# A change to a kernel

A Trainium2 kernel in raw Bass. Each change is traced through the code before it is run; then its result is given, and at the end why.

## The inputs

From the reference program:

~~~python
kernel_name = 'mk_perceiver_d4_seqx_r4_d2d5de'
~~~

The reference program's inputs, by name, type and shape:

~~~text
x: float32 [1, 128, 256]
ctx_768: float32 [1, 12544, 192]
mask_BxS2_bk0: bool [1, 12544]
L0_xattn_W_q: float32 [256, 512]
L0_xattn_W_k: float32 [192, 512]
L0_xattn_W_v: float32 [192, 512]
L0_xattn_W_o: float32 [512, 256]
L0_xattn_b_o: float32 [256]
L0_attn_Wq: float32 [256, 256]
L0_attn_bq: float32 [256]
L0_attn_Wk: float32 [256, 256]
L0_attn_bk: float32 [256]
L0_attn_Wv: float32 [256, 256]
L0_attn_bv: float32 [256]
L0_attn_Wo: float32 [256, 256]
L0_attn_bo: float32 [256]
L0_ffn_router_w: float32 [256, 8]
L0_ffn_gate_w: float32 [8, 256, 256]
L0_ffn_up_w: float32 [8, 256, 256]
L0_ffn_down_w: float32 [8, 256, 256]
L0_ffn_shared_gate_w: float32 [256, 512]
L0_ffn_shared_up_w: float32 [256, 512]
L0_ffn_shared_down_w: float32 [512, 256]
L1_xattn_w_q: float32 [256, 1024]
L1_xattn_w_kv: float32 [192, 2048]
L1_xattn_w_out: float32 [1024, 256]
L1_xattn_b_out: float32 [256]
L1_attn_Wq: float32 [256, 256]
L1_attn_bq: float32 [256]
L1_attn_Wk: float32 [256, 256]
L1_attn_bk: float32 [256]
L1_attn_Wv: float32 [256, 256]
L1_attn_bv: float32 [256]
L1_attn_Wo: float32 [256, 256]
L1_attn_bo: float32 [256]
L1_ffn_router_w: float32 [32, 256]
L1_ffn_expert_weights: float32 [32, 256, 256]
L2_xattn_Wq: float32 [256, 256]
L2_xattn_bq: float32 [256]
L2_xattn_Wk: float32 [192, 256]
L2_xattn_bk: float32 [256]
L2_xattn_Wv: float32 [192, 256]
L2_xattn_bv: float32 [256]
L2_xattn_Wo: float32 [256, 256]
L2_xattn_bo: float32 [256]
L2_attn_Wq: float32 [256, 256]
L2_attn_Wk: float32 [256, 256]
L2_attn_Wv: float32 [256, 256]
L2_attn_Wo: float32 [256, 256]
L2_attn_sep_gate: float32 []
L2_attn_align_gate: float32 []
L2_attn_coh_gate: float32 []
L2_ffn_router_w: float32 [64, 256]
L2_ffn_w_gate: float32 [64, 256, 192]
L2_ffn_w_up: float32 [64, 256, 192]
L2_ffn_w_down: float32 [64, 192, 256]
L2_ffn_ws_gate_up: float32 [256, 384]
L2_ffn_ws_down: float32 [192, 256]
L3_xattn_wq: float32 [256, 256]
L3_xattn_bq: float32 [256]
L3_xattn_wk: float32 [192, 256]
L3_xattn_bk: float32 [256]
L3_xattn_wv: float32 [192, 256]
L3_xattn_bv: float32 [256]
L3_xattn_wo: float32 [256, 256]
L3_xattn_bo: float32 [256]
L3_attn_W_qkv: float32 [256, 768]
L3_attn_b_qkv: float32 [768]
L3_attn_W_out: float32 [256, 256]
L3_attn_b_out: float32 [256]
L3_attn_rel_bias: float32 [513, 16]
L3_ffn_w1: float32 [8, 256, 128]
L3_ffn_b1: float32 [8, 128]
L3_ffn_w2: float32 [8, 128, 256]
L3_ffn_b2: float32 [8, 256]
L3_ffn_centroids: float32 [8, 256]
L3_ffn_w_route: float32 [8, 256]
~~~

## The kernel

This version passes the check below. Parts that the changes do not touch are left out, as marked.

~~~python
from contextlib import ExitStack
import concourse.bass as bass
from concourse import mybir
ALU = mybir.AluOpType
ACT = mybir.ActivationFunctionType
AX_X = mybir.AxisListType.X
F32 = mybir.dt.float32
BF16 = mybir.dt.bfloat16
U8 = mybir.dt.uint8
U32 = mybir.dt.uint32
RMAX = bass.bass_isa.ReduceOp.max
P = 128
D = 256
DC = D // P
C = 192
CB = C - P
KEYS = 12544
TILES = KEYS // P
G = 7
GROUPS = TILES // G
BODY = 2 * G
ITERS = GROUPS // 2
HG = 8
QC = HG * P
BANK = 512
GK = G * P
S_A, S_D, S_B, S_C, S_R, S_ONE, S_L = 0, 128, 256, 384, 512, 704, 706
S_W = S_L + C
S_P1 = 256
BIAS_HI, BIAS_LO = 64, 96
NEG = -1.7e38
NEG_ATTN = -1e30
CLAMP = 10000.0
MAX_REL = 256
EPS = 1e-5
RING = 4
XH = [8, 16, 16, 16]
XD = [64, 64, 16, 16]
SWEEPS = [1, 2]
SWEEP0 = [0, 1]
WH = 16
WP = WH // 2
VW = 2 * WH + 2
UNITS = 2 * TILES
UBODY = 2 * BODY
LEAD = 3
SLOTS = 4
PROJ = 15
AH = [8, 2, 16, 16]
AD = [32, 128, 16, 16]
AS = [8, 1, 16, 16]
ASCALE = [32 ** -0.5, 0.25, 0.25, 0.25]
NE = [10, 16, 65, 8]
NE0 = [sum(NE[:i]) for i in range(5)]
FW = [256, 0, 192, 0]
LAYERS = 4
def sweep_loop(eng, body, peel_first, peel_last):
    lo, hi = int(peel_first), ITERS - int(peel_last)
    for it in range(lo):
        body(it)
    with eng.Fori(lo, hi) as it:
        body(it)
    for it in range(hi, ITERS):
        body(it)
def wait_count(eng, sem, count):
    if isinstance(count, int) and count <= 0:
        return
    eng.wait_ge(sem, count)
def build(nc, io, out, stages=12):
    with ExitStack() as ctx:
        def sb(name, shape, dt=F32):
            return ctx.enter_context(nc.sbuf_tensor(name, shape, dt))
        named = {}
        def sem(name):
            if name not in named:
                named[name] = ctx.enter_context(nc.semaphore(name))
            return named[name]
        ps = ctx.enter_context(nc.psum_tensor("ps", [P, 8, BANK], F32))
        psf = ps[:].rearrange("p b n -> p (b n)")
        def bank(b, n=1):
            return psf[:, b * BANK:(b + n) * BANK]
        kst = nc.dram_tensor("keys_T", [2, 2, GROUPS, D, GK], BF16, kind="Internal").ap()
        vst = nc.dram_tensor("values", [2, GROUPS, P, G * WH * VW], BF16, kind="Internal").ap()
        stream = nc.dram_tensor("ctx_stream", [GROUPS, P, G, S_W], BF16, kind="Internal").ap()
# ... lines 85 to 99 left out
        ctx_in = o_rows[:].rearrange("p h c -> p (h c)")[:, 0:2 * G * C].rearrange("p (b g c) -> p b g c", b=2, g=G)
        sregion = sb("stream_region", [P, 2 * G * (S_W + S_P1)], BF16)
        sbuf2 = sregion[:, 0:2 * G * S_W].rearrange("p (b g w) -> p b g w", b=2, g=G)
# ... lines 103 to 111 left out
        WKW = 16 * (C + 1)
# ... lines 113 to 134 left out
        p32 = sb("p32", [P, SLOTS, QC])
        runmax = p32[:, 0:2]
        parts = sb("p_parts", [P, 2, SLOTS, QC], BF16)
        phi, plo = parts[:, 0], parts[:, 1]
# ... lines 139 to 191 left out
        PIECES = [(qh_a, S_A), (ql_a, S_A), (qh_a, S_C), (q_bb, S_B), (q_d2, S_D)]
        in_landed = [sem("ctx_in_landed0"), sem("ctx_in_landed1")]
        stream_out = [sem("stream_written0"), sem("stream_written1")]
# ... lines 195 to 202 left out
        XW_DMAS = [5, 5, 2, 2]
        AW_DMAS = [4, 4, 4, 4]
# ... lines 205 to 207 left out
        block = ctx.enter_context(nc.Block())
        def plain_wait(eng, s, count):
            if isinstance(count, int):
                if count > 0:
                    eng.wait_ge(s, count)
                return
            count = eng.snap(count)
            eng.wait_ge(s, count)
            eng.sem_inc(sem("waits_passed"), 1)
        ctx_rows = io["ctx"].rearrange("(p t) c -> p t c", t=TILES)
        layers = (stages + 2) // 3
        def has(kind, layer):
            return 3 * layer + kind < stages
# ... lines 221 to 246 left out
        CONSTS_ALL = 16 * len(consts)
        EARLY = 2
        def load_xw(sp, L):
            h, d = XH[L], XD[L]
            inner = h * d if L < 2 else WP * P
            sp.dma_start(xwq[:, :, 0:inner], io[f"x{L}_wq"].rearrange("(c p) n -> p c n", p=P)).then_inc(xw_landed, 16)
            if L >= 2:
                sp.dma_start(xwo2, io[f"x{L}_wo"].rearrange("(c p) n -> p c n", p=P)).then_inc(xw_landed, 16)
                return
            sp.dma_start(xwk[0:d, 0:h, :], io[f"x{L}_wkT"]).then_inc(xw_landed, 16)
            sp.dma_start(xwva[:, 0:inner], io[f"x{L}_wv"][0:P, :]).then_inc(xw_landed, 16)
            sp.dma_start(xwvb[:, 0:inner], io[f"x{L}_wv"][P:C, :]).then_inc(xw_landed, 16)
            sp.dma_start(xwo[0:d, 0:h, :], io[f"x{L}_wo"].rearrange("(h d) n -> d h n", d=d)).then_inc(xw_landed, 16)
        def load_aw(sp, L):
            for j, n in enumerate("qkvo"):
                sp.dma_start(aw[:, :, j * D:(j + 1) * D],
                             io[f"a{L}_w{n}"].rearrange("(c p) n -> p c n", p=P)).then_inc(aw_landed, 16)
        def ring_parts(L, e):
            if L == 0:
                f = FW[0]
                if e < 8:
                    g, u, d = io["L0_ffn_gate_w"][e], io["L0_ffn_up_w"][e], io["L0_ffn_down_w"][e]
                else:
                    o = (e - 8) * f
                    g, u = io["L0_ffn_shared_gate_w"][:, o:o + f], io["L0_ffn_shared_up_w"][:, o:o + f]
                    d = io["L0_ffn_shared_down_w"][o:o + f, :]
                return g, u, d
            if L == 2:
                return (io["L2_ffn_w_gate"][e], io["L2_ffn_w_up"][e], io["L2_ffn_w_down"][e])
        def gu_view(slot, f):
            return ring[:, slot, 0:2 * DC * f].rearrange("p (c n) -> p c n", c=DC)
        def dn_view(slot, f):
            return ring[0:f // 2, slot, 1024:1024 + 2 * D].rearrange("p (c n) -> p c n", c=2)
        RING_DMAS = [3, 2, 3, 2]
        def ring_slot_at(L, e):
            return (NE0[L] + e) % RING
        def landed_before(slot, L):
            n = 0
            for l in range(L):
                n += 16 * RING_DMAS[l] * len([e for e in range(NE[l]) if (NE0[l] + e) % RING == slot])
            return n
        def landed_at(L, e):
            slot = (NE0[L] + e) % RING
            k = len([i for i in range(e + 1) if (NE0[L] + i) % RING == slot])
            return landed_before(slot, L) + 16 * RING_DMAS[L] * k
# ... lines 292 to 317 left out
        def load_ring2_loop(sp):
            with sp.Fori(1, 16) as it:
                for j in range(RING):
                    slot = (NE0[2] + j) % RING
                    s = ring_landed[slot]
                    f = FW[2]
                    plain_wait(sp, sem("ring_used"), it * RING + (NE0[2] + j - RING + 1))
                    v = gu_view(slot, f)
                    e = it * RING + j
                    sp.dma_start(v[:, :, 0:f], io["L2_ffn_w_gate"][bass.ds(e, 1)].rearrange(
                        "o (c p) n -> p (o c) n", p=P)).then_inc(s, 16)
                    sp.dma_start(v[:, :, f:2 * f], io["L2_ffn_w_up"][bass.ds(e, 1)].rearrange(
                        "o (c p) n -> p (o c) n", p=P)).then_inc(s, 16)
                    sp.dma_start(dn_view(slot, f), io["L2_ffn_w_down"][bass.ds(e, 1)].rearrange(
                        "o (c p) n -> p (o c) n", p=f // 2)).then_inc(s, 16)
        @block.sync
        def _(sp):
            for d, s in consts[:EARLY]:
                sp.dma_start(d, s).then_inc(sem("early_landed"), 16)
            def ctx_load(g, b):
                sp.dma_start(ctx_in[:, b], ctx_rows[:, bass.ds(g * G, G), :]).then_inc(in_landed[b], 16)
            def ctx_store(it, b):
                plain_wait(sp, sem("dve_split"), it * 2 + b + 1)
                plain_wait(sp, sem("pool_split"), (it * 2 + b + 1) * 3)
                sp.dma_start(stream[bass.ds(it * 2 + b, 1)].rearrange("o p g w -> p (o g) w"),
                             sbuf2[:, b]).then_inc(stream_out[b], 16)
            ctx_load(0, 0)
            ctx_load(1, 1)
            sp.dma_start(qf_a[:], io["kv23"][0:P, :]).then_inc(sem("kv_weights_landed"), 16)
            sp.dma_start(qf_b[0:CB + 1, :], io["kv23"][P:C + 1, :]).then_inc(sem("kv_weights_landed"), 16)
            load_xw(sp, 0)
            load_aw(sp, 0)
            for d, s in consts[EARLY:]:
                sp.dma_start(d, s).then_inc(const_landed, 16)
            for e in range(RING):
                load_ring(sp, 0, e)
            def kv_store(it, b):
                g = it * 2 + b
                plain_wait(sp, sem("proj_lo"), g * PROJ + 8)
                for l in range(2):
                    for hl in range(2):
                        sp.dma_start(kst[l, hl, bass.ds(g, 1)].rearrange("o (m p) n -> p (o m) n", p=P),
                                     kstage[:, 2 * l:2 * l + 2, hl, :]).then_inc(sem("keys_written"), 16)
                plain_wait(sp, sem("proj_lo"), g * PROJ + PROJ)
                for l in range(2):
                    sp.dma_start(vst[l, bass.ds(g, 1)].rearrange("o p n -> p (o n)"),
                                 vstage[:, l].rearrange("p g h w -> p (g h w)")
                                 ).then_inc(sem("values_written"), 16)
# ... lines 366 to 373 left out
            for b in range(2):
                sp.wait_ge(stream_out[b], 16 * ITERS)
            sp.wait_ge(sem("keys_written"), 64 * GROUPS)
            sp.wait_ge(sem("values_written"), 32 * GROUPS)
            for L in range(layers):
                if L >= 2:
                    l = L - 2
                    def k_load(g, b):
                        for j, hl in enumerate((0, 1, 0)):
                            sp.dma_start(kbuf[32 * j:32 * j + 32, b],
                                         kst[l, hl, bass.ds(g, 1)].rearrange("o (j r) n -> r (o j) n", r=32)
                                         ).then_inc(k_landed[b], 16)
                    def max_k_loads(it):
                        for b in range(2):
                            if isinstance(it, int):
                                sp.wait_ge(sem("attn_done"), L)
                            else:
                                plain_wait(sp, sem("low_max_scores"), it * UBODY + (UNITS * l + 2 * G * (b - 1)))
                            k_load(it * 2 + b, b)
                    def kv_loads(it):
                        for b in range(2):
                            if isinstance(it, int):
                                sp.wait_ge(sem("low_max_scores"), UNITS * (l + 1) - 2 * G * (1 - b))
                            else:
                                plain_wait(sp, sem("low_pv_done"), it * UBODY + (UNITS * l + 2 * G * (b - 1)))
                            k_load(it * 2 + b, b)
                            sp.dma_start(vbuf[:, b].rearrange("p g h w -> p (g h w)"),
                                         vst[l, bass.ds(it * 2 + b, 1)].rearrange("o p n -> p (o n)")
                                         ).then_inc(v_landed[b], 16)
                    sweep_loop(sp, max_k_loads, True, False)
                    sweep_loop(sp, kv_loads, True, False)
                for s in range(SWEEPS[L] if L < 2 else 0):
                    n = SWEEP0[L] + s
                    def max_loads(it):
                        for b in range(2):
                            g = it * 2 + b
                            plain_wait(sp, sem("max_scores_ready"), it * BODY + (TILES * n + G * (b - 1)))
                            sp.dma_start(sbuf1[:, b], stream[bass.ds(g, 1), :, :, 0:S_P1].rearrange(
                                "o p g w -> p (o g) w")).then_inc(p1_landed[b], 16)
                    def pv_loads(it):
                        for b in range(2):
                            g = it * 2 + b
                            if isinstance(it, int) and it == 0 and s == 0 and L > 0:
                                sp.wait_ge(sem("attn_done"), L)
                            plain_wait(sp, sem("pv_done"), it * BODY + (TILES * n + G * (b - 1)))
                            sp.dma_start(sbuf2[:, b], stream[bass.ds(g, 1)].rearrange(
                                "o p g w -> p (o g) w")).then_inc(p2_landed[b], 16)
# ... lines 421 to 446 left out
        def _(pool):
            g = nc.gpsimd
            chain = [0]
            def link(ins):
                chain[0] += 1
                ins.then_inc(sem("pool_chain"), 1)
                pool.wait_ge(sem("pool_chain"), chain[0])
            link(g.memset(ident[:], 0.0))
            link(g.affine_select(out=ident[:], in_=ident[:], compare_op=ALU.not_equal, fill=1.0, base=0,
# ... lines 456 to 460 left out
            link(g.memset(sbuf2[CB:P, :, :, S_D:S_D + P], 0.0))
            link(g.memset(sbuf2[BIAS_HI:BIAS_HI + 1, :, :, S_D:S_D + P], 1.0))
            link(g.memset(sbuf2[BIAS_LO:BIAS_LO + 1, :, :, S_D:S_D + P], 1.0))
            g.memset(sbuf2[:, :, :, S_ONE:S_ONE + 2], 1.0).then_inc(sem("consts_made"), 1)
            pool.wait_ge(sem("consts_made"), 1)
            pool.wait_ge(sem("keep_ready"), 1)
            link(g.partition_all_reduce(alive[:], any_keep[:], P, RMAX))
            g.memset(nan1[:], 0.0).then_inc(sem("alive_ready"), 1)
            pool.wait_ge(sem("alive_ready"), 1)
            def rows(it):
                for b in range(2):
                    n = it * 2 + b
                    plain_wait(pool, in_landed[b], (it + 1) * 16)
                    plain_wait(pool, stream_out[b], it * 16)
                    plain_wait(pool, sem("proj_psum"), (n - 1) * PROJ)
                    g.tensor_copy(sbuf2[:, b, :, S_R:S_R + C], ctx_in[:, b]).then_inc(sem("pool_split"), 1)
                    pool.wait_ge(sem("pool_split"), n * 3 + 1)
                    g.tensor_tensor(sbuf2[:, b, :, S_L:S_L + C], ctx_in[:, b], sbuf2[:, b, :, S_R:S_R + C],
                                    ALU.subtract).then_inc(sem("pool_split"), 1)
                    plain_wait(pool, sem("act_split"), (n + 1) * 2)
                    g.tensor_copy(sbuf2[0:CB, b, :, S_D:S_D + P], sbuf2[0:CB, b, :, S_B:S_B + P]
                                  ).then_inc(sem("pool_split"), 1)
            sweep_loop(pool, rows, True, False)
            H2 = P // 2
            for w in windows:
                link(g.memset(w[:], 0.0))
            for w in (win_causal, win_band):
                link(g.affine_select(out=w[:], in_=w[:], compare_op=ALU.is_ge, fill=NEG_ATTN, base=0,
                                     pattern=[[-1, P]], channel_multiplier=1))
            link(g.memset(win_block[0:H2, H2:P], NEG_ATTN))
            link(g.memset(win_block[H2:P, 0:H2], NEG_ATTN))
            link(g.memset(win_causal[H2:P, 0:H2], NEG_ATTN))
            g.affine_select(out=win_band[:], in_=win_band[:], compare_op=ALU.is_ge, fill=NEG_ATTN, base=H2 - 1,
                            pattern=[[1, P]], channel_multiplier=-1).then_inc(sem("windows_ready"), 1)
            pool.wait_ge(sem("windows_ready"), 1)
            def low_pool(L):
                l = L - 2
                pool.wait_ge(sem("attn_done"), L)
                g.memset(kbuf[96:P], 1.0).then_inc(sem("key_ones"), 1)
                pool.wait_ge(sem("key_ones"), l + 1)
                if L == 2:
                    pool.wait_ge(sem("low_max_merged"), 1)
                else:
                    pool.wait_ge(sem("low_max_taken"), UNITS * (l + 1))
                g.partition_all_reduce(maxl, p32[:, 0:2].rearrange("p a n -> p (a n)"), P, RMAX
                                       ).then_inc(sem("low_max_ready"), 1)
                pool.wait_ge(sem("low_max_ready"), l + 1)
                base = UNITS * l
                def units(it):
                    for u in range(UBODY):
                        at = it * UBODY + (base + u)
                        if L == 2:
                            pool.wait_ge(sem("low_hi_ready"), at + 1)
                            g.tensor_tensor(plo[:, u % SLOTS], p32[:, u % SLOTS], phi[:, u % SLOTS], ALU.subtract
                                            ).then_inc(sem("low_lo_ready"), 1)
                        else:
                            plain_wait(pool, sem("low_exp_ready"), at + 1)
                            plain_wait(pool, sem("low_pv_done"), at + (1 - SLOTS))
                            g.tensor_copy(phi[:, u % SLOTS], p32[:, u % SLOTS]).then_inc(sem("low_hi_ready"), 1)
                sweep_loop(pool, units, False, False)
                if L == 2:
                    pool.wait_ge(sem("nan_local"), 1)
                    g.partition_all_reduce(nana[:], nan1[:], P, RMAX).then_inc(sem("nan_ready"), 1)
            for L in range(layers):
                for s in range(SWEEPS[L] if L < 2 else 0):
                    n = SWEEP0[L] + s
                    pool.wait_ge(sem("max_merged"), n + 1)
                    g.partition_all_reduce(maxall[:], runmax[:, 0, :], P, RMAX).then_inc(sem("max_ready"), 1)
                    if L == 1 and s == 0:
                        pool.wait_ge(sem("max_ready"), n + 1)
                        pool.wait_ge(sem("attn_done"), 1)
                        link(g.memset(win_block[:], 0.0))
                        g.affine_select(out=win_block[:], in_=win_block[:], compare_op=ALU.not_equal, fill=1.0,
                                        base=1 - P, pattern=[[1, P]], channel_multiplier=1
                                        ).then_inc(sem("reversal_ready"), 1)
                        pool.wait_ge(sem("reversal_ready"), 1)
                if L >= 2:
                    low_pool(L)
        @block.tensor
        def _(pe):
            t = nc.tensor
            def turn_x(s):
                pe.wait_ge(sem("xn_ready"), s + 1)
                for c in range(DC):
                    m = t.transpose(bank(0)[:, c * P:(c + 1) * P], xn[:, c * P:(c + 1) * P], ident[:])
                m.then_inc(sem("xnT_psum"), 1)
                pe.wait_ge(sem("xnT_ready"), s + 1)
            pe.wait_ge(sem("consts_made"), 1)
            def turn_ctx(g, b):
                pe.wait_ge(in_landed[b], (g - b) * 8 + 16)
                wait_count(pe, sem("dve_split"), g)
                for k in range(G):
                    t.transpose(bank(0, 2)[:, k * P:(k + 1) * P], ctx_in[:, b, k, 0:P], ident[:])
                for k in range(G):
                    m = t.transpose(bank(2, 2)[0:CB, k * P:(k + 1) * P], ctx_in[:, b, k, P:C], ident[:])
                m.then_inc(sem("ctxT_psum"), 1)
            def project_ctx(g, b):
                pe.wait_ge(sem("dve_split"), g + 1)
                pe.wait_ge(sem("pool_split"), g * 3 + 3)
                u = 0
                for mt in range(4):
                    for lo, hi in ((0, 4), (4, G)):
                        wait_count(pe, sem("proj_lo"), g * PROJ + (u - 2))
                        o = bank(5 + u % 3)[:, 0:(hi - lo) * P]
                        for i, (w, c) in enumerate(PIECES):
                            m = t.matmul(o, w[:, mt * P:(mt + 1) * P], sbuf2[:, b, lo:hi, c:c + P],
                                         start=(i == 0), stop=(i == len(PIECES) - 1))
                        m.then_inc(sem("proj_psum"), 1)
                        u += 1
                for k in range(G):
                    wait_count(pe, sem("proj_lo"), g * PROJ + (u - 2))
                    for i, (w, c) in enumerate(PIECES):
                        m = t.matmul(bank(5 + u % 3), sbuf2[:, b, k, c:c + P], w[:, 512:1024],
                                     start=(i == 0), stop=(i == len(PIECES) - 1))
                    m.then_inc(sem("proj_psum"), 1)
                    u += 1
            pe.wait_ge(sem("kv_pieces_ready"), 1)
            turn_ctx(0, 0)
            def prepare(it):
                last = isinstance(it, int) and it == ITERS - 1
                for b in range(2):
                    if not (last and b == 1):
                        turn_ctx(it * 2 + (b + 1), 1 - b)
                    project_ctx(it * 2 + b, b)
# ... lines 585 to 657 left out
                    def pv_tiles(it):
                        last = isinstance(it, int) and it == ITERS - 1
                        for k in range(BODY):
                            if k < BODY - 1:
                                scores(it, k + 1)
                            elif not last:
                                scores(it + 1, 0)
                            pv(it, k)
# ... lines 666 to 669 left out
                def turn_o(q):
                    if q >= 2:
                        pe.wait_ge(sem("oTa_ready"), q0 + q - 1)
                        pe.wait_ge(sem("oTb_ready"), q0 + q - 1)
                    for j in range(4):
                        t.transpose(bank(4 + q % 2)[:, j * P:(j + 1) * P], o_rows[:, 4 * q + j, 0:P], ident[:])
                    for j in range(4):
                        m = t.transpose(bank(6 + q % 2)[0:CB, j * P:(j + 1) * P], o_rows[:, 4 * q + j, P:C],
                                        ident[:])
                    m.then_inc(sem("oT_psum"), 1)
# ... lines 680 to 692 left out
                def project(q):
                    pe.wait_ge(sem("avT_ready"), q0 + q + 1)
                    for j in range(4):
                        h = 4 * q + j
                        m = t.matmul(bank(2)[:, 0:D], avT[0:d, q % 2, j * P:(j + 1) * P], xwo[0:d, h, :],
                                     start=(h == 0), stop=(h == h_n - 1))
                    m.then_inc(sem("wo_used"), 1)
# ... lines 700 to 719 left out
                def pair_scores(b, k, half):
                    sc = bank(4 + 2 * half, 2)
                    for j in range(4):
                        m = t.matmul(sc[:, j * 256:(j + 1) * 256],
                                     kbuf[:, b, 4 * half + j, k * P:(k + 1) * P],
                                     mq[:, (4 * half + j) * 256:(4 * half + j + 1) * 256], start=True, stop=True)
                    return m
                def max_units(it):
                    for u in range(UBODY):
                        b, k, half = u // (2 * G), u // 2 % G, u % 2
                        if u % (2 * G) == 0:
                            pe.wait_ge(k_landed[b], it * 48 + 48 * (2 * ITERS * l + 1))
                        wait_count(pe, sem("low_max_taken"), it * UBODY + (base + u - 1))
                        pair_scores(b, k, half).then_inc(sem("low_max_scores"), 1)
# ... lines 734 to 740 left out
                def scores(it, u):
                    b, k, half = u // (2 * G), u // 2 % G, u % 2
                    if u % (2 * G) == 0:
                        pe.wait_ge(k_landed[b], it * 48 + 48 * (2 * ITERS * l + ITERS + 1))
                    wait_count(pe, freed, it * UBODY + ((0 if L == 2 else base) + u - 1))
                    pair_scores(b, k, half).then_inc(sem("low_scores"), 1)
# ... lines 747 to 750 left out
                    pe.wait_ge(sem("low_lo_ready"), it * UBODY + (base + u + 1))
# ... lines 752 to 763 left out
                    m.then_inc(sem("low_pv_done"), 1)
                def units(it):
                    last = isinstance(it, int) and it == ITERS - 1
                    for u in range(UBODY):
                        if u + LEAD < UBODY:
                            scores(it, u + LEAD)
                        elif not last:
                            scores(it + 1, u + LEAD - UBODY)
                        pv(it, u)
# ... lines 773 to 838 left out
            def route(L, e):
                turn_x(3 * L + 2)
                if L == 0:
                    pe.wait_ge(const_landed, CONSTS_ALL - 16 * EARLY)
                for c in range(DC):
                    m = t.matmul(bank(1)[:, 0:e], xnT[:, c, :], rw[:, L, c, 0:e], start=(c == 0), stop=(c == DC - 1))
                m.then_inc(sem("logits_psum"), 1)
# ... lines 846 to 850 left out
                def gate_up(slot, landed, count, par, free):
                    pe.wait_ge(ring_landed[slot], landed)
                    wait_count(pe, sem("h_ready"), free)
                    v = gu_view(slot, f)
                    for half in range(2):
                        for c in range(DC):
                            m = t.matmul(bank(4 + 2 * par + half)[:, 0:f], xnT[:, c, :],
                                         v[:, c, half * f:(half + 1) * f], start=(c == 0), stop=(c == DC - 1))
                    m.then_inc(sem("gu_psum"), 1)
                def down(slot, par, h_at):
                    pe.wait_ge(sem("h_ready"), h_at)
                    for c in range(2):
                        m = t.transpose(bank(par)[0:fc, c * P:(c + 1) * P], h_s[:, par, c * fc:(c + 1) * fc],
                                        ident[:])
                    m.then_inc(sem("hT_psum"), 1)
                    pe.wait_ge(sem("hT_ready"), h_at)
                    dn = dn_view(slot, f)
                    for c in range(2):
                        m = t.matmul(bank(2)[:, 0:D], hT[0:fc, par, c * P:(c + 1) * P], dn[:, c, :],
                                     start=False, stop=False, skip_group_check=True)
                    m.then_inc(sem("ring_used"), 1)
# ... lines 872 to 878 left out
                def slot_of(e):
                    return (NE0[L] + e) % RING
# ... lines 881 to 896 left out
            def ffn1():
                route(1, 32)
                for e in range(NE[1]):
                    pe.wait_ge(ring_landed[(NE0[1] + e) % RING], landed_at(1, e))
                    if e >= 2:
                        pe.wait_ge(sem("l1_step"), 2 * (e - 1))
                    v = gu_view((NE0[1] + e) % RING, 256)
                    for c in range(DC):
                        m = t.matmul(bank(4 + e % 2), xnT[:, c, :], v[:, c, :], start=(c == 0), stop=(c == DC - 1))
                    m.then_inc(sem("ring_used"), 1)
                pe.wait_ge(sem("ffn_done"), 2)
# ... lines 908 to 917 left out
                def up(e):
                    slot = (NE0[3] + e) % RING
                    pe.wait_ge(ring_landed[slot], landed_at(3, e))
                    if e >= 2:
                        pe.wait_ge(sem("gelu_ready"), e - 1)
                    w1 = ring[:, slot, 0:DC * P].rearrange("p (c n) -> p c n", c=DC)
                    for c in range(DC):
                        m = t.matmul(bank(4 + e % 2)[:, 0:P], w1[:, c, :], xnT[:, c, :], start=(c == 0),
                                     stop=(c == DC - 1))
                    m.then_inc(sem("w1_psum"), 1)
                def down(e):
                    slot = (NE0[3] + e) % RING
                    pe.wait_ge(sem("gelu_ready"), e + 1)
                    if e >= 2:
                        pe.wait_ge(sem("l3_taken"), e - 1)
                    t.matmul(bank(6 + e % 2)[:, 0:D], hT[:, e % 2, 0:P], ring[:, slot, 1024:1024 + D],
                             start=True, stop=True).then_inc(sem("ring_used"), 1)
# ... lines 935 to 939 left out
            for s in range(stages):
                L = s // 3
# ... lines 942 to 952 left out
        def _(act):
            a = nc.scalar
            def std(s):
                act.wait_ge(sem("var_ready"), s + 1)
                a.activation(rstd[:], rstd[:], ACT.Sqrt).then_inc(sem("std_ready"), 1)
            def split_ctx(g, b):
                act.wait_ge(sem("ctxT_psum"), g + 1)
                wait_count(act, stream_out[b], (g - b) * 8)
                a.activation(sbuf2[:, b, :, S_A:S_A + P],
                             bank(0, 2)[:, 0:GK].rearrange("p (g k) -> p g k", g=G), ACT.Copy
                             ).then_inc(sem("act_split"), 1)
                a.activation(sbuf2[0:CB, b, :, S_B:S_B + P],
                             bank(2, 2)[0:CB, 0:GK].rearrange("p (g k) -> p g k", g=G), ACT.Copy
                             ).then_inc(sem("act_split"), 1)
            def proj_high(g):
                u = 0
                wait_count(act, sem("keys_written"), g * 64)
                for mt in range(4):
                    for lo, hi in ((0, 4), (4, G)):
                        act.wait_ge(sem("proj_psum"), g * PROJ + (u + 1))
                        a.activation(kstage[:, mt, 0, lo * P:hi * P], bank(5 + u % 3)[:, 0:(hi - lo) * P], ACT.Copy
                                     ).then_inc(sem("proj_hi"), 1)
                        u += 1
                wait_count(act, sem("values_written"), g * 32)
                for k in range(G):
                    act.wait_ge(sem("proj_psum"), g * PROJ + (u + 1))
                    a.activation(vstage[:, :, k, :, 0:WH],
                                 bank(5 + u % 3).rearrange("p (l h w) -> p l h w", l=2, h=WH), ACT.Copy
                                 ).then_inc(sem("proj_hi"), 1)
                    u += 1
            split_ctx(0, 0)
            def prepare(it):
                last = isinstance(it, int) and it == ITERS - 1
                for b in range(2):
                    if not (last and b == 1):
                        split_ctx(it * 2 + (b + 1), 1 - b)
                    proj_high(it * 2 + b)
            sweep_loop(act, prepare, True, True)
            def xattn_low(L):
                l = L - 2
                base = UNITS * l
                def units(it):
                    for u in range(UBODY):
                        at = it * UBODY + (base + u)
                        sl = p32[:, u % SLOTS]
                        if L == 2:
                            act.wait_ge(sem("low_shifted"), at + 1)
                            a.activation(sl, sl, ACT.Exp).then_inc(sem("low_exp_ready"), 1)
                            act.wait_ge(sem("low_exp_ready"), at + 1)
                            wait_count(act, sem("low_pv_done"), at + (1 - SLOTS))
                            a.activation(phi[:, u % SLOTS], sl, ACT.Copy).then_inc(sem("low_hi_ready"), 1)
                        else:
                            act.wait_ge(sem("low_scores"), at + 1)
                            act.wait_ge(sem("low_lo_ready"), at + (1 - SLOTS))
                            a.activation(sl, bank(4 + 2 * (u % 2), 2), ACT.Exp).then_inc(sem("low_exp_ready"), 1)
                sweep_loop(act, units, L == 2, False)
            def xattn(L):
                h_n, d = XH[L], XD[L]
                for s in range(SWEEPS[L]):
# ... lines 1012 to 1018 left out
                    a.activation(qf_b[0:CB + 1, :], bank(6, 2)[0:CB + 1, :], ACT.Copy if L else ACT.Identity,
                                 scale=sc if L else qscale0[0:CB + 1, 0:1]).then_inc(sem("qf_ready"), 1)
                    base = TILES * n
                    def exps(it):
                        for k in range(BODY):
                            act.wait_ge(sem("scores_ready"), it * BODY + (base + k + 1))
                            src = bank(4 + 2 * (k % 2), 2)
                            wait_count(act, sem("p_ready"), it * BODY + (base + k - 1))
                            bias = maskneg[:, bass.ds(it * BODY + k, 1)] if L == 0 else 0.0
                            a.activation(p32[:, k % 2], src, ACT.Exp, bias=bias).then_inc(sem("p32_ready"), 1)
                    sweep_loop(act, exps, n == 0, False)
                q0 = sum(XH[:L]) // 4
                for q in range(h_n // 4):
                    act.wait_ge(sem("oT_psum"), q0 + q + 1)
                    if q >= 2:
                        act.wait_ge(sem("avT_psum"), q0 + q - 1)
                    a.activation(oT_b[:, q % 2, :], bank(6 + q % 2)[0:CB, :], ACT.Copy).then_inc(sem("oTb_ready"), 1)
            def attn(L):
                n = AS[L] * P
# ... lines 1038 to 1046 left out
                act.wait_ge(sem("attn_pT_psum"), L + 1)
                a.activation(a_T[:, 0:n], bank(0, 4)[:, 0:n], ACT.Copy).then_inc(sem("attn_pT_ready"), 1)
            def ffn_glu(L):
                f = FW[L]
# ... lines 1051 to 1053 left out
                b0 = 0 if L == 0 else NE[0]
                def one(par, at):
                    act.wait_ge(sem("gu_psum"), at)
                    wait_count(act, sem("h_ready"), at - 2)
                    a.activation(g_s[:, par, 0:f], bank(4 + 2 * par)[:, 0:f], ACT.Silu).then_inc(sem("silu"), 1)
                if L == 0:
# ... lines 1060 to 1066 left out
            def ffn1():
                act.wait_ge(sem("route_shifted"), 2)
                a.activation(prob[:, 0:32], logit[:, 0:32], ACT.Exp).then_inc(sem("route_exp"), 1)
# ... lines 1070 to 1082 left out
            for s in range(stages):
                L = s // 3
# ... lines 1085 to 1096 left out
        def _(dve):
            v = nc.vector
            chain = [0]
            def link(ins):
                chain[0] += 1
                ins.then_inc(sem("dve_chain"), 1)
                dve.wait_ge(sem("dve_chain"), chain[0])
            def norm(s):
                link(v.bn_stats(stats[:], x[:]))
                link(v.bn_aggr(mv[:], stats[:]))
                v.tensor_scalar(rstd[:], mv[:, 1:2], EPS, None, ALU.add).then_inc(sem("var_ready"), 1)
                dve.wait_ge(sem("std_ready"), s + 1)
                link(v.reciprocal(rstd[:], rstd[:]))
                v.tensor_scalar(xn[:], x[:], mv[:, 0:1], rstd[:, 0:1], ALU.subtract, ALU.mult
                                ).then_inc(sem("xn_ready"), 1)
                dve.wait_ge(sem("xnT_psum"), s + 1)
                v.tensor_copy(xnT[:].rearrange("p c n -> p (c n)"), bank(0)[:, 0:D]).then_inc(sem("xnT_ready"), 1)
                dve.wait_ge(sem("xnT_ready"), s + 1)
# ... lines 1115 to 1124 left out
            def split_weights():
                link(v.tensor_copy(qh_a[:], qf_a[:]))
                v.tensor_tensor(ql_a[:], qf_a[:], qh_a[:], ALU.subtract)
                v.tensor_copy(q_bb[0:CB, :], qf_b[0:CB, :])
                v.tensor_copy(q_bb[CB:P, :], qf_b[0:CB, :])
                link(v.tensor_copy(q_d1[0:CB + 1, :], qf_b[0:CB + 1, :]))
                v.tensor_tensor(q_d2[0:CB, :], qf_b[0:CB, :], q_d1[0:CB, :], ALU.subtract)
                v.tensor_copy(q_d2[BIAS_HI:BIAS_HI + 1, :], q_d1[BIAS_HI:BIAS_HI + 1, :])
                v.tensor_tensor(q_d2[BIAS_LO:BIAS_LO + 1, :], qf_b[BIAS_HI:BIAS_HI + 1, :],
                                q_d1[BIAS_HI:BIAS_HI + 1, :], ALU.subtract).then_inc(sem("kv_pieces_ready"), 1)
            dve.wait_ge(sem("kv_weights_landed"), 32)
            split_weights()
            dve.wait_ge(sem("consts_made"), 1)
            by_half = ident[:].rearrange("p (a b c) -> p b a c", a=4, b=2)
            v.tensor_reduce(half_a[:], by_half[:, 0], mybir.AxisListType.XY, ALU.add)
            v.tensor_reduce(half_b[:], by_half[:, 1], mybir.AxisListType.XY, ALU.add)
            def split_ctx(g, b):
                dve.wait_ge(sem("act_split"), g * 2 + 1)
                v.tensor_tensor(sbuf2[:, b, :, S_C:S_C + P],
                                bank(0, 2)[:, 0:GK].rearrange("p (g k) -> p g k", g=G),
                                sbuf2[:, b, :, S_A:S_A + P], ALU.subtract)
                dve.wait_ge(sem("act_split"), g * 2 + 2)
                v.tensor_tensor(sbuf2[CB:P, b, :, S_B:S_B + P],
                                bank(2, 2)[0:CB, 0:GK].rearrange("p (g k) -> p g k", g=G),
                                sbuf2[0:CB, b, :, S_B:S_B + P], ALU.subtract).then_inc(sem("dve_split"), 1)
            def proj_low(g):
                u = 0
                for mt in range(4):
                    for lo, hi in ((0, 4), (4, G)):
                        dve.wait_ge(sem("proj_hi"), g * PROJ + (u + 1))
                        v.tensor_tensor(kstage[:, mt, 1, lo * P:hi * P], bank(5 + u % 3)[:, 0:(hi - lo) * P],
                                        kstage[:, mt, 0, lo * P:hi * P], ALU.subtract
                                        ).then_inc(sem("proj_lo"), 1)
                        u += 1
                for k in range(G):
                    dve.wait_ge(sem("proj_hi"), g * PROJ + (u + 1))
                    v.tensor_tensor(vstage[:, :, k, :, WH + 1:2 * WH + 1],
                                    bank(5 + u % 3).rearrange("p (l h w) -> p l h w", l=2, h=WH),
                                    vstage[:, :, k, :, 0:WH], ALU.subtract).then_inc(sem("proj_lo"), 1)
                    u += 1
            split_ctx(0, 0)
            def prepare(it):
                last = isinstance(it, int) and it == ITERS - 1
                for b in range(2):
                    if not (last and b == 1):
                        split_ctx(it * 2 + (b + 1), 1 - b)
                    proj_low(it * 2 + b)
# ... lines 1172 to 1175 left out
            def xattn(L):
# ... lines 1177 to 1185 left out
                for s in range(SWEEPS[L]):
# ... lines 1187 to 1196 left out
                    v.tensor_tensor(q_d1[BIAS_LO:BIAS_LO + 1, :], qf_b[BIAS_HI:BIAS_HI + 1, :],
                                    q_d1[BIAS_HI:BIAS_HI + 1, :], ALU.subtract).then_inc(sem("q_hi_ready"), 1)
                    link(v.memset(runmax[:], NEG))
                    def take_max(it):
                        for k in range(BODY):
                            dve.wait_ge(sem("max_scores_ready"), it * BODY + (base + k + 1))
                            wait_count(dve, sem("max_taken"), it * BODY + (base + k - 1))
                            if L == 0:
                                v.scalar_tensor_tensor(runmax[:, k % 2], bank(4 + 2 * (k % 2), 2),
                                                       maskneg[:, bass.ds(it * BODY + k, 1)], runmax[:, k % 2],
                                                       ALU.add, ALU.max).then_inc(sem("max_taken"), 1)
                            else:
                                v.tensor_tensor(runmax[:, k % 2], bank(4 + 2 * (k % 2), 2), runmax[:, k % 2],
                                                ALU.max).then_inc(sem("max_taken"), 1)
# ... lines 1211 to 1218 left out
                    v.tensor_tensor(q_d2[BIAS_LO:BIAS_LO + 1, :], qf_b[hi, :], q_d2[hi, :],
                                    ALU.subtract).then_inc(sem("q_all_ready"), 1)
                    def split_p(it, k):
                        dve.wait_ge(sem("p32_ready"), it * BODY + (base + k + 1))
                        wait_count(dve, sem("pv_done"), it * BODY + (base + k - 1))
                        v.tensor_copy(phi[:, k % 2], p32[:, k % 2]).then_inc(sem("phi_ready"), 1)
                        dve.wait_ge(sem("phi_ready"), it * BODY + (base + k + 1))
                        v.tensor_tensor(plo[:, k % 2], p32[:, k % 2], phi[:, k % 2], ALU.subtract
                                        ).then_inc(sem("p_ready"), 1)
                    def p_tiles(it):
                        for k in range(BODY):
                            split_p(it, k)
# ... lines 1231 to 1253 left out
            def xattn_low(L):
# ... lines 1255 to 1272 left out
                def take_max(it):
                    for u in range(UBODY):
                        dve.wait_ge(sem("low_max_scores"), it * UBODY + (base + u + 1))
                        wait_count(dve, sem("low_max_taken"), it * UBODY + (base + u - 1))
                        v.tensor_tensor(runmax[:, u % 2], bank(4 + 2 * (u % 2), 2), runmax[:, u % 2],
                                        ALU.max).then_inc(sem("low_max_taken"), 1)
# ... lines 1279 to 1295 left out
                def units(it):
                    for u in range(UBODY):
                        at = it * UBODY + (base + u)
                        if L == 2:
                            dve.wait_ge(sem("low_scores"), at + 1)
                            wait_count(dve, sem("low_lo_ready"), at + (1 - SLOTS))
                            v.tensor_scalar(p32[:, u % SLOTS], bank(4 + 2 * (u % 2), 2), CLAMP, -CLAMP, ALU.min,
                                            ALU.max).then_inc(sem("low_clipped"), 1)
                            dve.wait_ge(sem("low_clipped"), at + 1)
                            v.tensor_tensor(p32[:, u % SLOTS], p32[:, u % SLOTS],
                                            maxl[:, (u % 2) * QC:(u % 2 + 1) * QC], ALU.subtract
                                            ).then_inc(sem("low_shifted"), 1)
                        else:
                            dve.wait_ge(sem("low_hi_ready"), at + 1)
                            v.tensor_tensor(plo[:, u % SLOTS], p32[:, u % SLOTS], phi[:, u % SLOTS], ALU.subtract
                                            ).then_inc(sem("low_lo_ready"), 1)
                sweep_loop(dve, units, L == 2, False)
                dve.wait_ge(sem("low_pv_done"), base + UNITS)
                def joined(acc, dst):
                    d3 = dst.rearrange("p (h n) -> p h n", h=WH)
                    link(v.tensor_copy(d3, acc[:, :, WH + 1:2 * WH + 1]))
                    link(v.tensor_tensor(d3, acc[:, :, 0:WH], d3, ALU.add))
                    link(v.tensor_copy(den[:], acc[:, :, WH]))
                    link(v.reciprocal(rden[:], den[:]))
                    return v.tensor_tensor(d3, d3, rden[:].unsqueeze(2).to_broadcast([P, WH, WH]), ALU.mult)
                if L == 2:
# ... lines 1322 to 1341 left out
            def attn(L):
# ... lines 1343 to 1367 left out
                def per_head(t2):
                    return t2[:, 0:heads].unsqueeze(2).to_broadcast([P, heads, P])
# ... lines 1370 to 1377 left out
                else:
# ... lines 1379 to 1381 left out
                    link(v.tensor_scalar(a_m[:, 0:heads], a_m[:, 0:heads], 1.0 / P, None, ALU.mult))
                    v.tensor_tensor(U3, S3, per_head(a_m), ALU.subtract).then_inc(sem("l2_centred"), 1)
                    link(v.tensor_scalar(ngates[:], gates[:], -1.0, None, ALU.mult))
                    dve.wait_ge(sem("l2_act"), 2)
# ... lines 1386 to 1390 left out
                link(v.tensor_reduce(a_m[:, 0:heads], S3, AX_X, ALU.max))
                v.tensor_tensor(S3, S3, per_head(a_m), ALU.subtract).then_inc(sem("attn_shifted"), 1)
                dve.wait_ge(sem("attn_probs"), L + 1)
                link(v.tensor_reduce(a_s[:, 0:heads], S3, AX_X, ALU.add))
# ... lines 1395 to 1410 left out
            def softmax_route(L, e):
                dve.wait_ge(sem("logits_psum"), L + 1)
                link(v.tensor_reduce(rmax[:], bank(1)[:, 0:e], AX_X, ALU.max))
                v.tensor_scalar(logit[:, 0:e], bank(1)[:, 0:e], rmax[:, 0:1], None, ALU.subtract
                                ).then_inc(sem("route_shifted"), 1)
                dve.wait_ge(sem("route_exp"), L + 1)
                link(v.tensor_reduce(rsum[:], prob[:, 0:e], AX_X, ALU.add))
                link(v.reciprocal(rinv[:], rsum[:]))
                link(v.tensor_scalar(prob[:, 0:e], prob[:, 0:e], rinv[:, 0:1], None, ALU.mult))
            def pick_top(e, k):
                link(v.memset(prob[:, e:e + 8], -1.0))
                link(v.max(top8[:], prob[:, 0:e]))
                if k < 8:
                    link(v.memset(top8[:, k:8], -1.0))
                link(v.match_replace(probr[:, 0:e + 8], top8[:], prob[:, 0:e + 8], -2.0))
                link(v.scalar_tensor_tensor(comb[:, 0:e], probr[:, 0:e], -2.0, prob[:, 0:e], ALU.is_equal, ALU.mult))
            def finish(L, value):
                v.tensor_tensor(x[:], value, x[:], ALU.add).then_inc(sem("ffn_done"), 1)
                dve.wait_ge(sem("ffn_done"), L + 1)
            def ffn_glu(L):
# ... lines 1431 to 1444 left out
                b0 = 0 if L == 0 else NE[0]
                def hidden(e, par, at):
                    dve.wait_ge(sem("silu"), at)
                    wait_count(dve, sem("hT_psum"), at - 2)
                    v.scalar_tensor_tensor(h_s[:, par, 0:f], g_s[:, par, 0:f], comb[:, bass.ds(e, 1)],
                                           bank(5 + 2 * par)[:, 0:f], ALU.mult, ALU.mult
                                           ).then_inc(sem("h_ready"), 1)
                def turned(par, at):
                    dve.wait_ge(sem("hT_psum"), at)
                    v.tensor_copy(hT[0:fc, par, :], bank(par)[0:fc, 0:2 * P]).then_inc(sem("hT_ready"), 1)
# ... lines 1455 to 1520 left out
            for s in range(stages):
                L = s // 3
# ... lines 1523 to 1533 left out
STAGES = 12
def kernel(**inputs):
# ... lines 1536 to 1548 left out
    for L, (q, k, v, o) in enumerate(xn):
        inner = XH[L] * XD[L]
        if L >= 2:
            lay[f"x{L}_wq"] = np.tile(a[q].reshape(D, WP, 1, 32), (1, 1, 4, 1)).reshape(D, WP * P)
# ... lines 1553 to 1590 left out
    for n, v in lay.items():
        v = np.ascontiguousarray(v)
        arrays[f"in_{n}"] = v
        io[n] = nc.dram_tensor(f"in_{n}", v.shape, mybir.dt.from_np(v.dtype), kind="ExternalInput").ap()
    out = nc.dram_tensor("out_x", (1, P, D), F32, kind="ExternalOutput").ap()
# ... lines 1596 to 1599 left out
~~~

## The check

Each version is built for the chip and then run in the instruction-level simulator with its race detector on. The run must end, and the outputs must be finite and agree with the reference within bounds. A version can fail by a data race, a semaphore race, a deadlock, NaN or inf, wrong values, a read of memory that it has not written, or a refusal by the build. The simulator fills memory that was never written with NaN and refuses most reads of bytes that still belong to an earlier tile.

## Change 1, to the kernel above

~~~diff
--- before.py
+++ after.py
@@ -338,7 +338,7 @@
                 sp.dma_start(ctx_in[:, b], ctx_rows[:, bass.ds(g * G, G), :]).then_inc(in_landed[b], 16)
             def ctx_store(it, b):
                 plain_wait(sp, sem("dve_split"), it * 2 + b + 1)
-                plain_wait(sp, sem("pool_split"), (it * 2 + b + 1) * 3)
+                plain_wait(sp, sem("pool_split"), it * 2 + (b + 1))
                 sp.dma_start(stream[bass.ds(it * 2 + b, 1)].rearrange("o p g w -> p (o g) w"),
                              sbuf2[:, b]).then_inc(stream_out[b], 16)
             ctx_load(0, 0)
@@ -470,16 +470,9 @@
             def rows(it):
                 for b in range(2):
                     n = it * 2 + b
-                    plain_wait(pool, in_landed[b], (it + 1) * 16)
-                    plain_wait(pool, stream_out[b], it * 16)
-                    plain_wait(pool, sem("proj_psum"), (n - 1) * PROJ)
-                    g.tensor_copy(sbuf2[:, b, :, S_R:S_R + C], ctx_in[:, b]).then_inc(sem("pool_split"), 1)
-                    pool.wait_ge(sem("pool_split"), n * 3 + 1)
+                    pool.wait_ge(sem("act_rows"), n + 1)
                     g.tensor_tensor(sbuf2[:, b, :, S_L:S_L + C], ctx_in[:, b], sbuf2[:, b, :, S_R:S_R + C],
                                     ALU.subtract).then_inc(sem("pool_split"), 1)
-                    plain_wait(pool, sem("act_split"), (n + 1) * 2)
-                    g.tensor_copy(sbuf2[0:CB, b, :, S_D:S_D + P], sbuf2[0:CB, b, :, S_B:S_B + P]
-                                  ).then_inc(sem("pool_split"), 1)
             sweep_loop(pool, rows, True, False)
             H2 = P // 2
             for w in windows:
@@ -509,16 +502,11 @@
                 def units(it):
                     for u in range(UBODY):
                         at = it * UBODY + (base + u)
-                        if L == 2:
-                            pool.wait_ge(sem("low_hi_ready"), at + 1)
-                            g.tensor_tensor(plo[:, u % SLOTS], p32[:, u % SLOTS], phi[:, u % SLOTS], ALU.subtract
-                                            ).then_inc(sem("low_lo_ready"), 1)
-                        else:
-                            plain_wait(pool, sem("low_exp_ready"), at + 1)
-                            plain_wait(pool, sem("low_pv_done"), at + (1 - SLOTS))
-                            g.tensor_copy(phi[:, u % SLOTS], p32[:, u % SLOTS]).then_inc(sem("low_hi_ready"), 1)
-                sweep_loop(pool, units, False, False)
+                        pool.wait_ge(sem("low_hi_ready"), at + 1)
+                        g.tensor_tensor(plo[:, u % SLOTS], p32[:, u % SLOTS], phi[:, u % SLOTS], ALU.subtract
+                                        ).then_inc(sem("low_lo_ready"), 1)
                 if L == 2:
+                    sweep_loop(pool, units, False, False)
                     pool.wait_ge(sem("nan_local"), 1)
                     g.partition_all_reduce(nana[:], nan1[:], P, RMAX).then_inc(sem("nan_ready"), 1)
             for L in range(layers):
@@ -549,6 +537,7 @@
             def turn_ctx(g, b):
                 pe.wait_ge(in_landed[b], (g - b) * 8 + 16)
                 wait_count(pe, sem("dve_split"), g)
+                wait_count(pe, sem("act_split"), g * 3)
                 for k in range(G):
                     t.transpose(bank(0, 2)[:, k * P:(k + 1) * P], ctx_in[:, b, k, 0:P], ident[:])
                 for k in range(G):
@@ -556,7 +545,7 @@
                 m.then_inc(sem("ctxT_psum"), 1)
             def project_ctx(g, b):
                 pe.wait_ge(sem("dve_split"), g + 1)
-                pe.wait_ge(sem("pool_split"), g * 3 + 3)
+                pe.wait_ge(sem("act_split"), g * 3 + 3)
                 u = 0
                 for mt in range(4):
                     for lo, hi in ((0, 4), (4, G)):
@@ -964,6 +953,10 @@
                 a.activation(sbuf2[0:CB, b, :, S_B:S_B + P],
                              bank(2, 2)[0:CB, 0:GK].rearrange("p (g k) -> p g k", g=G), ACT.Copy
                              ).then_inc(sem("act_split"), 1)
+                a.activation(sbuf2[0:CB, b, :, S_D:S_D + P],
+                             bank(2, 2)[0:CB, 0:GK].rearrange("p (g k) -> p g k", g=G), ACT.Copy
+                             ).then_inc(sem("act_split"), 1)
+                a.activation(sbuf2[:, b, :, S_R:S_R + C], ctx_in[:, b], ACT.Copy).then_inc(sem("act_rows"), 1)
             def proj_high(g):
                 u = 0
                 wait_count(act, sem("keys_written"), g * 64)
@@ -1139,11 +1132,11 @@
             v.tensor_reduce(half_a[:], by_half[:, 0], mybir.AxisListType.XY, ALU.add)
             v.tensor_reduce(half_b[:], by_half[:, 1], mybir.AxisListType.XY, ALU.add)
             def split_ctx(g, b):
-                dve.wait_ge(sem("act_split"), g * 2 + 1)
+                dve.wait_ge(sem("act_split"), g * 3 + 1)
                 v.tensor_tensor(sbuf2[:, b, :, S_C:S_C + P],
                                 bank(0, 2)[:, 0:GK].rearrange("p (g k) -> p g k", g=G),
                                 sbuf2[:, b, :, S_A:S_A + P], ALU.subtract)
-                dve.wait_ge(sem("act_split"), g * 2 + 2)
+                dve.wait_ge(sem("act_split"), g * 3 + 2)
                 v.tensor_tensor(sbuf2[CB:P, b, :, S_B:S_B + P],
                                 bank(2, 2)[0:CB, 0:GK].rearrange("p (g k) -> p g k", g=G),
                                 sbuf2[0:CB, b, :, S_B:S_B + P], ALU.subtract).then_inc(sem("dve_split"), 1)
@@ -1306,6 +1299,9 @@
                                             maxl[:, (u % 2) * QC:(u % 2 + 1) * QC], ALU.subtract
                                             ).then_inc(sem("low_shifted"), 1)
                         else:
+                            dve.wait_ge(sem("low_exp_ready"), at + 1)
+                            dve.wait_ge(sem("low_pv_done"), at + (1 - SLOTS))
+                            v.tensor_copy(phi[:, u % SLOTS], p32[:, u % SLOTS]).then_inc(sem("low_hi_ready"), 1)
                             dve.wait_ge(sem("low_hi_ready"), at + 1)
                             v.tensor_tensor(plo[:, u % SLOTS], p32[:, u % SLOTS], phi[:, u % SLOTS], ALU.subtract
                                             ).then_inc(sem("low_lo_ready"), 1)
~~~

### Trace

1. Hunks in diff order.
- `ctx_store`: the `pool_split` threshold becomes `it * 2 + (b + 1)`.
- Pool `rows`: the S_R and S_D copies and four waits go. A wait on new `act_rows` at n+1 arrives, and one `pool_split` increment per group remains.
- `low_pool`: the L == 3 `phi` copy goes, and the sweep runs only for L == 2.
- `turn_ctx`: adds a wait for `act_split` at 3g. `project_ctx` waits for `act_split` 3g+3 instead of `pool_split` 3g+3.
- ACT `split_ctx`: a third activation reads `bank(2, 2)[0:CB]` into S_D (counts `act_split`), and a fourth reads `ctx_in` into S_R (counts `act_rows`).
- DVE `split_ctx`: thresholds become 3g+1 and 3g+2.
- DVE `xattn_low`, L == 3: takes over the `phi` copy with its two waits.

2. Counts. ACT gives three `act_split` per group: S_A makes 3g+1, S_B 3g+2, S_D 3g+3. At g = 0 these are 1, 2, 3; at g = 7 they are 22, 23, 24; at g = 13 they are 40, 41, 42. DVE needs S_A for its first subtract and S_B for its second, so 3g+1 and 3g+2 name the right producers. `project_ctx` at 3g+3 covers S_D. `pool_split` is g+1 after group g, and `ctx_store` with g = it*2+b asks for g+1. The counts agree.

3. Is `ctx_in[:, b]` loaded before ACT reads it? Pool's wait on `in_landed` is gone. ACT first passes `act.wait_ge(sem("ctxT_psum"), g + 1)`. That increment comes from a PE transpose issued after `pe.wait_ge(in_landed[b], (g - b) * 8 + 16)`: for g = 2, b = 0 this is 32, the second load. Pool's read follows through `act_rows`. The load is ordered before both.

4. Does the S_R, S_D or S_L write overtake readers of the previous group in that buffer? ACT also waits `stream_out[b]` at (g-b)*8: g = 2 gives 16, so store 0 is complete. PE order is turn(0), turn(1), project(0), turn(2), project(1). The `ctxT_psum` count for turn(2) follows project(0), and the PSUM page of the Trainium skill says matmuls complete in program order, so S_D of buffer 0 is free. Pool writes S_L only after `act_rows`, which inherits both facts. The removed `proj_psum` and `stream_out` waits are replaced by this chain.

5. Does `ctx_store` see every column? S_C and S_B's upper half come through `dve_split`. S_L comes through `pool_split`, which follows `act_rows`; S_R is that increment's own instruction, and S_D stands before it on ACT's FIFO with its own count. S_D rows 64 to 127 and S_ONE were set by Pool before `consts_made`, ahead of `rows`. The reload of `ctx_in` lies in lines 366 to 373, which are left out.

6. May PE overwrite banks 2 and 3 while the new S_D read is still in them? turn(g) for g = 1 now waits `act_split` 3, and for g = 13 it waits 39: all three activations of the previous group. The added line closes the PE side.

7. Which other engine uses banks 2 and 3 at that moment? ACT's third activation reads `bank(2, 2)[0:CB, 0:GK]`: GK = 896 fp32 over two banks, partitions 0 to 63. DVE's second subtract reads the same slice, after `dve.wait_ge(sem("act_split"), g * 3 + 2)`. At g = 0 that is met at 2, when S_B completes; the S_D activation brings 3. Does anything order DVE's read against the S_D activation? ACT waits for nothing between S_B and S_D, and DVE does not wait for 3. In the old version S_B was ACT's last read of these banks, and Pool copied S_D out of SBUF.

8. Do they overlap in time? By the Trainium skill's VectorE page (SBUF latency aside), ACT from PSUM costs about (172+896)/1.2 ≈ 890 ns and DVE about (120+896)/0.96 ≈ 1060 ns. With S_A done at time 0, ACT reads for S_B until 890 and for S_D from 890 to about 1780. DVE subtracts S_C until about 1060, then reads banks 2 and 3. Some 700 ns are shared, in every group. The skill's PSUM page counts ACT against DVE on one bank and quadrant as a collision, reads against reads included, with wrong data for the readers. The bytes themselves do not conflict as read and write; whether the detector reports a pair of reads is not shown by any printed line.

9. Low sweep, L == 3. base is 196, so at = 196 on the first unit. DVE waits `low_exp_ready` 197 and `low_pv_done` 193, copies to `phi` slot 0, raises `low_hi_ready` to 197, waits for it, then writes `plo`. ACT's reuse of the `p32` slot waits `low_lo_ready` at at-3, which follows both DVE reads. At the last unit, at = 391, the `low_pv_done` wait is 388. PE runs scores three units ahead, and pv(u) needs `low_lo_ready` of u only, so no cycle forms. For L == 2, Pool keeps its loop and `nan_local` part. The partly left-out body of `xattn_low` adds nothing visible.

10. Deadlock in the prepare phase? turn(1) needs `act_split` 3 and `dve_split` 1, both from group 0, whose only inputs are turn(0) and the load. `act_rows` precedes Pool, Pool precedes the store, and the store precedes ACT's group g+2. The chain only moves forward.

11. Legality: the new ACT reads are PSUM and SBUF fp32, the writes SBUF bf16; partitions 0 to 63 match in and out. Pool touches no PSUM. Nothing is refused on the printed lines.

12. Weighing. Data dependences, counts and buffer reuse close. The open place is ACT's S_D read of banks 2 and 3 beside DVE's subtract, unordered in all 14 groups and overlapping by estimate from the first. A checker that treats bank sharing as the chip does would stop there with a PSUM bank conflict; one that looks only at read against write would let the version pass. The forecast leans to the conflict, with real doubt.

Verdict before the run: it fails with a data race (chance of passing: 45 in 100).

### Result

The version failed with a data race.

~~~text
PsumBankConflict: PSUM bank conflict (core 0): DVE READ(ps) and the earlier Activation READ(ps) both use PSUM bank 2, partitions 0-31, and nothing orders them: the earlier instruction is Activation instruction #3 and engine DVE is only synchronized with Activation instructions through #2.
Prior Instruction I-11582 : ACT Activation out=[dt.bfloat16@stream_region_set+128:[[16156, 64], [898, 7], [1, 128]]] in=[dt.float32@ps_set+1024:[[4096, 64], [1, 896]], 0, 1, 0] func=ActivationFunctionType.Copy  update:S[act_split]++1
Current Instruction I-12944 : DVE TensorTensor wait:S[act_split]>=2 out=[dt.bfloat16@stream_region_set+1034240:[[16156, 64], [898, 7], [1, 128]]] in=[dt.float32@ps_set+1024:[[4096, 64], [1, 896]], dt.bfloat16@stream_region_set+256:[[16156, 64], [898, 7], [1, 128]]] op=AluOpType.subtract  update:S[dve_split]++1
~~~

## Trying a fix

Step 7 found this fault. Activation instruction #3 is the S_D copy; I-12944, the second subtract of group 0, waits for `act_split` at 2 and so knows only instruction #2. The wait needs 3g+3, so that DVE's read follows both ACT reads of banks 2 and 3.

~~~diff
--- before.py
+++ after.py
@@ -1137,5 +1137,5 @@
                                 bank(0, 2)[:, 0:GK].rearrange("p (g k) -> p g k", g=G),
                                 sbuf2[:, b, :, S_A:S_A + P], ALU.subtract)
-                dve.wait_ge(sem("act_split"), g * 3 + 2)
+                dve.wait_ge(sem("act_split"), g * 3 + 3)
                 v.tensor_tensor(sbuf2[CB:P, b, :, S_B:S_B + P],
                                 bank(2, 2)[0:CB, 0:GK].rearrange("p (g k) -> p g k", g=G),
~~~

The second subtract now follows the S_D activation in every group. ACT needs nothing from DVE between S_A and S_D, so no cycle forms, and ACT's next read of these banks follows `ctxT_psum`, which PE raises after `dve_split`. The first subtract uses banks 0 and 1 only. What remains is a second fault that the first hid, likely in the left-out `ctx_in` reload or in the L == 3 sweep; the printed counts agree, so a pass is likely. Chance of passing: 87 in 100.

The patched version passed the check.

The run confirms the cure in the simulator; the patched version was not run on a chip. DVE's second subtract gives up its overlap with the `S_D` activation, as that order requires. Copying `S_D` from `S_B` in `sbuf2` on ACT, behind a wait for `act_split` at `g * 3 + 2`, would instead spare the second PSUM read; this is untried. The forecast's "What remains is a second fault", placed as likely in the left-out `ctx_in` reload or in the L == 3 sweep, was a guess; the check reports none.

## Why change 1 failed

The rule that decides the case is on the skill's PSUM page: ACT and DVE on one bank and quadrant at once collide, reads against reads included, and the readers mostly get wrong data. The check asks for an order between the two whether or not their times overlap.

In the passing kernel `S_B` was ACT's last read of these banks, the wait for `g * 2 + 2` covered it, and Pool copied `S_D` from `sbuf2`. A chip would likely be harmed, by the trace's estimated times.

The trace in hindsight. The deciding step is 7: "ACT waits for nothing between S_B and S_D, and DVE does not wait for 3". Step 8 ties it to the bank rule, and its estimates put the shared time at about 1060 to 1780 ns.

Step 1 is false where it says "four waits go": the diff removes five from `rows`, on `in_landed`, `stream_out`, `proj_psum`, `pool_split` and `act_split`. Nothing later rests on that count.

The first result settles the doubt left in steps 8 and 12: the detector does report two reads. The reload of `ctx_in` in step 5 and parts of `xattn_low` in step 9 lie on left-out lines; the patched version passed with them as they are.

To carry over. When a change adds another PSUM access on one engine, check that every other engine's access to the same bank and quadrant is ordered against the added one too, even if both only read; renumbering a wait to the producer of its data is not enough.
